# A change to a kernel

A Trainium2 kernel in raw Bass. Each change is traced through the code before it is run; then its result is given, and at the end why.

## The inputs

From the reference program:

~~~python
kernel_name = 'mk_seq_preln_d2_jaxref_r8_4b84d8'
~~~

The reference program's inputs, by name, type and shape:

~~~text
L0_attn_in_features: float32 [16, 256, 128]
L0_attn_Wq: float32 [128, 128]
L0_attn_Wk: float32 [128, 128]
L0_attn_Wv: float32 [128, 128]
L0_attn_Wo: float32 [128, 128]
L0_ffn_router_w: float32 [128, 8]
L0_ffn_router_b: float32 [8]
L0_ffn_w1: float32 [8, 128, 512]
L0_ffn_b1: float32 [8, 512]
L0_ffn_w2: float32 [8, 512, 128]
L0_ffn_b2: float32 [8, 128]
L1_attn_wq: float32 [64, 128]
L1_attn_wk: float32 [64, 128]
L1_attn_wv: float32 [64, 128]
L1_attn_wo: float32 [128, 64]
L1_ffn_w_gate: float32 [128, 8]
L1_ffn_b_gate: float32 [8]
L1_ffn_W1: float32 [8, 128, 512]
L1_ffn_b1: float32 [8, 512]
L1_ffn_W2: float32 [8, 512, 128]
L1_ffn_b2: float32 [8, 128]
~~~

## The kernel

This version passes the check below. Parts that the changes do not touch are left out, as marked.

~~~python
import concourse.bass as bass
from concourse import mybir
from concourse.alu_op_type import AluOpType as ALU
from contextlib import ExitStack
F32 = mybir.dt.float32
BF16 = mybir.dt.bfloat16
I32 = mybir.dt.int32
ACT = mybir.ActivationFunctionType
AX = mybir.AxisListType
P = 128
NSEQ, S, D = 16, 256, 128
TPS = S // P
NT = NSEQ * TPS
H, DH = 16, 8
NQ = H // 4
EPS = 1e-5
NPART = 3
KS = NPART * NPART * DH
KM = KS + NPART
MASKED = -1e30
def counts(value):
# ... lines 22 to 86 stand in the diff
        @block.vector
        def _(dve):
# ... lines 89 to 111 stand in the diff
            return ctx.enter_context(nc.sbuf_tensor(name, shape, dt))
        def sem(name):
            return ctx.enter_context(nc.semaphore(name))
        xn = sb("xn", [P, TPS, D], F32)
        xnT = [sb(f"xnT{i}", [D, S], F32) for i in range(2)]
        parts = sb("parts", [P, 2, NPART, S], BF16)
        resid = sb("resid", [P, 2, S], F32)
        mx = sb("mx", [P, TPS, H], F32)
        mres = sb("mres", [P, TPS, H], F32)
        mpad = sb("mpad", [P, TPS, P], BF16)
# ... lines 122 to 126 left out
        on = sb("on", [P, TPS, D], F32)
        onT = sb("onT", [D, S], F32)
        qst, kst, vaug = t["qst"], t["kst"], t["vaug"]
        ident, identb = t["ident"], t["identb"]
# ... lines 131 to 134 left out
        xn_ready, xnT_done, xnT_ready = sem("xn_ready"), sem("xnT_done"), sem("xnT_ready")
        qk_done, part1_ready, resid_ready = sem("qk_done"), sem("part1_ready"), sem("resid_ready")
        part2_ready, parts_ready = sem("part2_ready"), sem("parts_ready")
        parts_stored = [sem(f"parts_stored{i}") for i in range(2)]
        stack_loaded = [sem(f"stack_loaded{i}") for i in range(NB)]
        def transfers(c, r, n, k):
            return (c + (n - r)) * (k * 16 // n)
        unit_done, unit_reduced = sem("unit_done"), sem("unit_reduced")
        msplit, mparts_ready = sem("msplit"), sem("mparts_ready")
        mT_done, mT_ready, mrows_loaded = sem("mT_done"), sem("mT_ready"), sem("mrows_loaded")
        v_done, v_ready = sem("v_done"), sem("v_ready")
        scores_done, probs_ready, av_done, oT_ready = sem("scores_done"), sem("probs_ready"), sem("av_done"), sem("oT_ready")
# ... lines 147 to 152 stand in the diff
        def run(eng, body, prologue, tail):
            prologue()
            body(0, 0, s4=False)
            body(1, 1)
            with eng.Fori(0, (NSEQ - 4) // NB) as i:
                for k in range(2, 2 + NB):
                    body(i * NB + k, k % NB)
            body(NSEQ - 2, (NSEQ - 2) % NB, s1=False)
            body(NSEQ - 1, (NSEQ - 1) % NB, s1=False, s2=False)
            tail(NSEQ - 1, (NSEQ - 1) % NB)
# ... lines 163 to 168 stand in the diff
                elif c > 0:
                    pe.wait_ge(xnT_ready, c)
                for s in range(TPS):
# ... lines 172 to 177 stand in the diff
                elif c > 0:
                    pe.wait_ge(resid_ready, c)
                nc.tensor.matmul(max_ps[:, 1, 0:S], t["wq0"][:], xnT[r % 2][:], start=True, stop=True)
                nc.tensor.matmul(max_ps[:, 1, S:2 * S], t["wk0"][:], xnT[r % 2][:], start=True, stop=True).then_inc(qk_done, 1)
            def project_v(c, r, normed):
                pe.wait_ge(xnT_ready, c + 1)
                if counts(c):
                    pe.wait_ge(v_ready, c)
                if counts(normed):
                    pe.wait_ge(on_ready, normed)
                for s in range(TPS):
# ... lines 189 to 191 left out
            def unit(c, r, k, projected):
                if k == 0:
                    pe.wait_ge(stack_loaded[r], transfers(c, r, NB, LD))
# ... lines 195 to 205 left out
                nc.tensor.matmul(bank[:, :, keys - P:keys], identb[:], t["mask_qk"][:, 0:n, :],
                                 start=True, stop=False, skip_group_check=True)
# ... lines 208 to 217 left out
            def scores(c, r, u):
                if u == 0:
                    pe.wait_ge(stack_loaded[r], transfers(c, r, NB, LD))
# ... lines 221 to 227 left out
                        nc.tensor.matmul(diag, identb[:], t["mask_kq"][:, 0:2, :], start=True, stop=False, skip_group_check=True)
# ... lines 229 to 233 left out
                        nc.tensor.matmul(sc_ps[:, 2, :].rearrange("p (h q) -> p h q", q=P), identb[:], t["mask_kq"][:],
                                         start=True, stop=False, skip_group_check=True)
# ... lines 236 to 270 left out
            def transpose_on(c):
                pe.wait_ge(on_ready, c + 1)
                for s in range(TPS):
                    last = nc.tensor.transpose(mix_ps[:, 0, s * P:(s + 1) * P], on[:, s, :], ident[:])
                last.then_inc(onT_done, 1)
            def project_out(c):
                pe.wait_ge(onT_ready, c + 1)
                for s in range(TPS):
                    last = nc.tensor.matmul(mix_ps[:, 0, S + s * P:S + (s + 1) * P], onT[:, s * P:(s + 1) * P],
                                            t["wo0"][:], start=True, stop=True)
                last.then_inc(out_done, 1)
            def prologue():
# ... lines 283 to 289 stand in the diff
            def body(b, r, s1=True, s2=True, s4=True):
                before, after, later = (r - 1) % NB, (r + 1) % NB, (r + 2) % NB
                seen = b + 3 if s1 else NSEQ
                def next_units(*ks):
                    if s2:
                        for k in ks:
                            unit(b + 1, after, k, b + 2 if k < 2 else seen)
                if s4:
                    values(b - 1, before, range(12, 14))
# ... lines 299 to 341 left out
        def _(act):
# ... lines 343 to 363 left out
            def exp(c, u):
                act.wait_ge(scores_done, c * NQ + u + 1)
                if counts((c - 1) * NQ + u + 1):
                    act.wait_ge(av_done, (c - 1) * NQ + u + 1)
                nc.scalar.activation(pT[u][:], sc_ps[:].rearrange("p a s -> p (a s)"), ACT.Exp,
                                     scale=float(DH) ** -0.5).then_inc(probs_ready, 1)
            def copy_onT(c):
                act.wait_ge(onT_done, c + 1)
# ... lines 372 to 381 stand in the diff
                    copy_xT(b + 2, (r + 2) % NB)
                exp(b, 0)
                if s1:
                    first_part(b + 2, (r + 2) % NB)
                exp(b, 1)
                exp(b, 2)
                exp(b, 3)
# ... lines 389 to 396 left out
        def _(dve):
# ... lines 398 to 405 left out
            def residual(c):
                dve.wait_ge(part1_ready, c + 1)
                if counts(c):
                    dve.wait_ge(parts_ready, c)
                nc.vector.tensor_tensor(resid[:], max_ps[:, 1, :].rearrange("p (w s) -> p w s", w=2), parts[:, :, 0, :],
                                        ALU.subtract).then_inc(resid_ready, 1)
                dve.wait_ge(resid_ready, c + 1)
                nc.vector.tensor_copy(parts[:, :, 1, :], resid[:]).then_inc(part2_ready, 1)
            def take_v(c, r):
# ... lines 415 to 417 left out
                nc.vector.tensor_copy(vaug[r % 2][:, :, :, 0:DH].rearrange("p s h d -> p (s h) d"),
                                      mix_ps[:, 1, 0:S].rearrange("p (g d) -> p g d", d=DH)).then_inc(v_ready, 1)
# ... lines 420 to 429 left out
            def split_max(c):
# ... lines 431 to 433 left out
                nc.vector.tensor_scalar(mparts[:, :, 0, :], mx[:], -1.0, None, ALU.mult).then_inc(msplit, 1)
                dve.wait_ge(msplit, 3 * c + 1)
                nc.vector.scalar_tensor_tensor(out=mres[:], in0=mx[:], scalar=-1.0, in1=mparts[:, :, 0, :],
                                               op0=ALU.mult, op1=ALU.subtract).then_inc(msplit, 1)
# ... lines 438 to 440 left out
                nc.vector.tensor_tensor(mparts[:, :, 2, :], mres[:], mparts[:, :, 1, :], ALU.subtract).then_inc(mparts_ready, 1)
# ... lines 442 to 447 left out
            def normalise_o(c):
# ... lines 449 to 452 left out
                nc.vector.reciprocal(rcp[:], o[:, :, :, DH]).then_inc(rcp_ready, 1)
# ... lines 454 to 456 left out
                nc.vector.tensor_tensor(on[:].rearrange("p s (h d) -> p s h d", d=DH), o[:, :, :, 0:DH],
                                        rcp[:].unsqueeze(3).to_broadcast([P, TPS, H, DH]), ALU.mult).then_inc(on_ready, 1)
            def add_x(c):
                dve.wait_ge(out_done, c + 1)
                xs = x[:, bass.ds(c * TPS, TPS), :].rearrange("p s d -> p (s d)")
                nc.vector.tensor_tensor(xs, mix_ps[:, 0, S:2 * S], xs, ALU.add).then_inc(x_added, 1)
                dve.wait_ge(x_added, c + 1)
# ... lines 464 to 478 stand in the diff
                        for k in ks:
                            reduce_unit(b + 1, k)
                if s1:
                    normalise(b + 2)
                next_units(0, 1)
                if s4:
                    take_oT(b - 1, (r - 1) % NB, 1)
# ... lines 486 to 499 left out
                normalise_o(b)
                add_x(b)
            run(dve, body, prologue, tail)
        @block.gpsimd
        def _(pool):
            def other_parts(c):
                pool.wait_ge(part2_ready, c + 1)
# ... lines 507 to 514 stand in the diff
            run(pool, body, prologue, lambda b, r: None)
        @block.sync
        def _(sp):
            def store_parts(c, r):
                p = r % 2
                ready, readers = value(sp, c + 1), value(sp, transfers(c - 2, (r - 2) % NB, NB, LD))
                sp.wait_ge(parts_ready, ready)
                if counts(readers):
                    sp.wait_ge(stack_loaded[(r - 2) % NB], readers)
                sp.dma_start(scratch[p].rearrange("w a d h s -> (d h) (w a) s"), parts[:].rearrange("p w a s -> p (w a) s")
                             ).then_inc(parts_stored[p], 16)
            def load_stack(c, r):
                p = r % 2
                stored, read = value(sp, transfers(c, p, 2, WR)), value(sp, NQ * (c - 3))
                sp.wait_ge(parts_stored[p], stored)
                if counts(read):
                    sp.wait_ge(scores_done, read)
                for i in range(NPART):
                    rows = slice(NPART * i * DH, NPART * (i + 1) * DH)
                    sp.dma_start(kst[r][rows, :, :], scratch[p][1].rearrange("a d h s -> (a d) (h s)")).then_inc(stack_loaded[r], 16)
                for i in range(NPART):
                    for a in range(NPART):
# ... lines 537 to 545 stand in the diff
                    load_stack(b + 2, (r + 2) % NB)
            run(sp, body, prologue, lambda b, r: None)
E, FF = 8, 512
FC = FF // P
RT = 2 * P
PK = 2 * FF + FC + 1
NOWHERE = 1 << 20
GT = 4
def n_tiles(slots):
    return (slots * NT * P - E) // RT + E
def route(nc, t, slots, w):
# ... lines 557 to 560 left out
    x, mean, rstd, cst = t["x"], t["mean"], t["rstd"], t["cst"]
    rev, thr, tix = cst[:, 0:E], cst[:, E:E + 16], cst[:, E + 16:E + 16 + NTL]
    pcol, iota = cst[:, E + 16 + n_tiles(2):E + 17 + n_tiles(2)], t["iotab"]
    ones = t["tri"][:, P:2 * P]
    after = t["afterb"]
    gates, takes, goes, eidx = t["gates"], t["takes"], t["goes"], t["eidx"]
    with ExitStack() as ctx:
        def sb(name, shape, dt):
            return ctx.enter_context(nc.sbuf_tensor(f"{name}_{w}", shape, dt))
        def ps(name, shape):
            return ctx.enter_context(nc.psum_tensor(f"{name}_{w}", shape, F32))
        def sem(name):
            return ctx.enter_context(nc.semaphore(name))
# ... lines 574 to 577 left out
        at = sb("at", [P, J, NPL], BF16)
# ... lines 579 to 593 left out
        rows_stored = [sem(f"rows_stored{i}") for i in range(2)]
        xr_ready, xT_done, xT_ready = sem("xr_ready"), sem("xT_done"), sem("xT_ready")
        lg_done, counted = sem("lg_done"), sem("counted")
        gate_in, gate_exp, ordered = sem("gate_in"), sem("gate_exp"), sem("ordered")
        hot_ready, low_ready, p_ready, j_ready = sem("hot_ready"), sem("low_ready"), sem("p_ready"), sem("j_ready")
        step = sem("step")
        block = ctx.enter_context(nc.Block())
# ... lines 601 to 607 left out
        def _(dve):
# ... lines 609 to 620 left out
            def link(ins):
                done[0] += 1
                ins.then_inc(step, 1)
                dve.wait_ge(step, done[0])
# ... lines 625 to 632 left out
            dve.wait_ge(lg_done, NT // GT)
            link(nc.vector.tensor_tensor(lg[:], lg_ps[:], t[f"br{w}"][:].unsqueeze(1).to_broadcast([P, NT, E]), ALU.add))
            pick_first(lg, 0)
            if slots == 2:
# ... lines 637 to 639 left out
                nc.vector.tensor_tensor(gtmp[:, 0, :], top[:, 1, :], top[:, 0, :], ALU.subtract).then_inc(gate_in, 1)
            else:
                nc.vector.tensor_tensor(l2[:], lg[:], over_e(top[:, 0, :]), ALU.subtract).then_inc(gate_in, 1)
# ... lines 643 to 663 left out
            for j in range(0, J, JC):
                js = slice(j, j + JC)
                nc.vector.tensor_tensor(at[:, js, :], high[:, js].unsqueeze(2).to_broadcast([P, JC, NPL]),
                                        iota[:, 0:NPL].unsqueeze(1).to_broadcast([P, JC, NPL]), ALU.is_equal).then_inc(hot_ready, 1)
                nc.vector.tensor_tensor(at_low[:, js, :], low[:, js].unsqueeze(2).to_broadcast([P, JC, P]),
                                        iota[:].unsqueeze(1).to_broadcast([P, JC, P]), ALU.is_equal).then_inc(low_ready, 1)
# ... lines 670 to 690 left out
        def _(pool):
            for j in range(0, J, JC):
                js = slice(j, j + JC)
                pool.wait_ge(hot_ready, j // JC + 1)
                nc.gpsimd.tensor_tensor(at_high[:, js, 1, :], at[:, js, :], after[:, js].unsqueeze(2).to_broadcast([P, JC, NPL]),
                                        ALU.mult).then_inc(j_ready, 1)
        @block.sync
        def _(sp):
            def body(g, par):
                ready = value(sp, g + 1)
                sp.wait_ge(xr_ready, ready)
                sp.dma_start(rows_v[:, bass.ds(g * GT, GT), :], xr[par][:]).then_inc(rows_stored[par], 16)
            run(sp, body)
            for par in range(2):
                sp.wait_ge(rows_stored[par], 16 * (NT // GT // 2))
        @block.scalar
        def _(act):
            def body(g, par):
                act.wait_ge(xT_done, g + 1)
                if counts(g - 1):
                    act.wait_ge(lg_done, g - 1)
                nc.scalar.copy(xrT[par][:], xT_ps[par][:]).then_inc(xT_ready, 1)
            run(act, body)
            act.wait_ge(gate_in, 1)
            if slots == 2:
                nc.scalar.activation(gtmp[:, 1, :], gtmp[:, 0, :], ACT.Exp).then_inc(gate_exp, 1)
            else:
                nc.scalar.activation(cand[:], l2[:], ACT.Exp).then_inc(gate_exp, 1)
            for j in range(0, J, JC):
                act.wait_ge(hot_ready, j // JC + 1)
                nc.scalar.mul(at_high[:, j:j + JC, 0, :], at[:, j:j + JC, :], pcol).then_inc(p_ready, 1)
        @block.tensor
        def _(pe):
# ... lines 724 to 728 left out
                    last = nc.tensor.transpose(xT_ps[par][:, k * P:(k + 1) * P], xr[par][:, k, :], t["ident"][:])
# ... lines 730 to 746 left out
            nc.tensor.matmul(pre_ps[:].rearrange("p j e -> p (j e)"), t["before"][:],
                             pick[:].rearrange("p k t e -> p (k t e)"), start=True, stop=True)
            nc.tensor.matmul(tot_ps[:].rearrange("p j e -> p (j e)"), t["onesb"][:],
                             pick[:].rearrange("p k t e -> p (k t e)"), start=True, stop=True).then_inc(counted, 1)
# ... lines 751 to 758 left out
def experts(nc, t, slots, w, ys):
    NTL, takes, goes = n_tiles(slots), t["takes"], t["goes"]
    ident, wpack, eidx = t["ident"], t[f"wpack{w}"], t["eidx"]
    with ExitStack() as ctx:
        def sb(name, shape, n=2, dt=F32):
            return [ctx.enter_context(nc.sbuf_tensor(f"{name}{i}_{w}", shape, dt)) for i in range(n)]
        def ps(name, shape):
            return ctx.enter_context(nc.psum_tensor(f"{name}_{w}", shape, F32))
        def sem(name):
            return ctx.enter_context(nc.semaphore(name))
# ... lines 769 to 773 left out
        xt_loaded = [sem(f"xt_loaded{i}") for i in range(4)]
        y_stored = [sem(f"y_stored{i}") for i in range(2)]
        xT_done, xT_ready, w1_ready, w2_ready = sem("xT_done"), sem("xT_ready"), sem("w1_ready"), sem("w2_ready")
        take_ready = sem("take_ready")
        h_done, hT_ready, yT_done, yT_ready, y_done, y_ready = (sem("h_done"), sem("hT_ready"), sem("yT_done"),
                                                                sem("yT_ready"), sem("y_done"), sem("y_ready"))
        block = ctx.enter_context(nc.Block())
# ... lines 781 to 793 left out
        def _(pool):
            last_place = pool.to_reg(slots * NT * P - 1)
            def gather(i, r):
                free, ready = value(pool, i - 3), value(pool, i + 1)
                pool.wait_ge(t["packs_loaded"], 16)
                if counts(free):
                    pool.wait_ge(xT_done, free)
                pool.wait_ge(take_ready, ready)
                for s in range(2):
                    nc.gpsimd.indirect_dma_start(out=xt[r][:, s, :], out_offset=None, in_=t["rows"],
                                                 in_offset=bass.IndirectOffsetOnAxis(ap=take[r][:, s:s + 1], axis=0)
                                                 ).then_inc(xt_loaded[r], 16)
            def scatter(i, par):
                ready = value(pool, i + 1)
                pool.wait_ge(t["packs_loaded"], 16)
                pool.wait_ge(y_ready, ready)
                for s in range(2):
                    nc.gpsimd.indirect_dma_start(out=ys, out_offset=bass.IndirectOffsetOnAxis(ap=go[par][:, s:s + 1], axis=0),
                                                 in_=yt[par][:, s, :], in_offset=None, bounds_check=last_place,
                                                 oob_is_err=False).then_inc(y_stored[par], 16)
            for i in range(3):
                gather(i, i)
            def body(i, r):
                if has(i + 3):
                    gather(i + 3, (r + 3) % 4)
                if has(i - 2):
                    scatter(i - 2, r % 2)
            run(pool, body)
            for par in range(2):
                pool.wait_ge(y_stored[par], 32 * ((NTL + 1 - par) // 2))
        @block.vector
        def _(dve):
# ... lines 826 to 852 left out
            dve.wait_ge(t["packs_loaded"], 16 * (w + 1))
# ... lines 854 to 866 left out
        def _(act):
            def relu(i, par):
                act.wait_ge(h_done, i + 1)
                if counts(i - 1):
                    act.wait_ge(yT_done, i - 1)
                for c in range(FC):
                    last = nc.scalar.activation(hT[par][:, c, :], h_ps[par][:, c // 2, (c % 2) * RT:(c % 2 + 1) * RT],
                                                ACT.Relu, bias=w1[par][:, FF + c:FF + c + 1])
                last.then_inc(hT_ready, 1)
            def take_yT(i, par):
                act.wait_ge(yT_done, i + 1)
                if counts(i - 1):
                    act.wait_ge(y_done, i - 1)
                nc.scalar.activation(yT[par][:], yT_ps[:, 0:RT], ACT.Identity, bias=w2[par][:, FF:FF + 1]).then_inc(yT_ready, 1)
            def copy_take(i, r):
                if not isinstance(i, int) or i >= 4:
                    act.wait_ge(xt_loaded[r], gathered(i - 4, r))
                nc.scalar.copy(take[r][:], takes[:, bass.ds(i * 2, 2)]).then_inc(take_ready, 1)
            for i in range(3):
                copy_take(i, i)
            def body(i, r):
                par = r % 2
                if has(i):
                    relu(i, par)
                if has(i + 3):
                    copy_take(i + 3, (r + 3) % 4)
                if has(i - 1):
                    take_yT(i - 1, 1 - par)
            run(act, body)
        @block.tensor
        def _(pe):
# ... lines 898 to 930 left out
            def body(i, r):
                par = r % 2
                first = isinstance(i, int) and i == 0
# ... lines 934 to 944 left out
def combine(nc, t, slots, w, ys, out=None):
    x, gates = t["x"], t["gates"]
    NCH = 8
# ... lines 948 to 951 left out
    with ExitStack() as ctx:
        back = ctx.enter_context(nc.sbuf_tensor(f"back_{w}", [P, slots, NT, D], F32))
        loaded = [ctx.enter_context(nc.semaphore(f"loaded{i}")) for i in range(NCH)]
        added = [ctx.enter_context(nc.semaphore(f"added{k}")) for k in range(slots)]
        weighed, stored = ctx.enter_context(nc.semaphore("weighed")), ctx.enter_context(nc.semaphore("stored"))
        block = ctx.enter_context(nc.Block())
        @block.sync
        def _(sp):
            for c in range(NCH):
                for k in range(slots):
                    sp.dma_start(back[:, k, c * CT:(c + 1) * CT, :], ys_v[k, c]).then_inc(loaded[c], 16)
            if out is not None:
                for c in range(NCH):
                    sp.wait_ge(added[slots - 1], (c + 1) * CT)
                    sp.dma_start(out_v[c], x[:, c * CT:(c + 1) * CT, :]).then_inc(stored, 16)
                sp.wait_ge(stored, 16 * NCH)
        if slots == 2:
            @block.scalar
            def _(act):
                for j in range(NT):
                    if j % CT == 0:
                        act.wait_ge(loaded[j // CT], 16 * slots)
                    nc.scalar.mul(back[:, 0, j, :], back[:, 0, j, :], gates[:, 0, j:j + 1]).then_inc(weighed, 1)
            @block.gpsimd
            def _(pool):
                for j in range(NT):
                    pool.wait_ge(weighed, j + 1)
                    nc.gpsimd.tensor_tensor(x[:, j, :], back[:, 0, j, :], x[:, j, :], ALU.add).then_inc(added[0], 1)
        @block.vector
        def _(dve):
            for i in range(NT + 1):
                if i < NT:
                    if slots == 2:
                        dve.wait_ge(added[0], i + 1)
                    elif i % CT == 0:
                        dve.wait_ge(loaded[i // CT], 16 * slots)
                    nc.vector.scalar_tensor_tensor(out=x[:, i, :], in0=back[:, slots - 1, i, :], scalar=gates[:, slots - 1, i:i + 1],
                                                   in1=x[:, i, :], op0=ALU.mult, op1=ALU.add).then_inc(added[slots - 1], 1)
                if out is None and i > 0:
                    dve.wait_ge(added[slots - 1], i)
                    nc.vector.bn_stats(t["stats"][:, i - 1, :], x[:, i - 1, :])
DL = 64
def linear_attention(nc, t, dram):
    x, mean, rstd, ident = t["x"], t["mean"], t["rstd"], t["ident"]
    LAST = 4
    with ExitStack() as ctx:
        def sb(name, shape):
            return [ctx.enter_context(nc.sbuf_tensor(f"{name}{i}", shape, F32)) for i in range(2)]
        def ps(name, shape):
            return ctx.enter_context(nc.psum_tensor(name, shape, F32))
        def sem(name):
            return ctx.enter_context(nc.semaphore(name))
# ... lines 1004 to 1009 left out
        zeroed, xn_ready, x_done, xnT_ready = sem("zeroed"), sem("xn_ready"), sem("x_done"), sem("xnT_ready")
        qkv_done, qkv_ready, e_done, e_ready = sem("qkv_done"), sem("qkv_ready"), sem("e_done"), sem("e_ready")
        f_done, f_ready, o_done, x_added, stats_done = sem("f_done"), sem("f_ready"), sem("o_done"), sem("x_added"), sem("stats_done")
        block = ctx.enter_context(nc.Block())
# ... lines 1014 to 1024 left out
        def _(sp):
            sp.dma_start(t["wpack1"][:], dram["wpack1"]).then_inc(t["packs_loaded"], 16)
        @block.vector
        def _(dve):
            def normalise(i, r):
                if counts(i - 1):
                    dve.wait_ge(x_done, i - 1)
                for s in range(TPS):
                    k = i * TPS + s
                    last = nc.vector.tensor_scalar(xn[r % 2][:, s, :], x[:, bass.ds(k, 1), :].rearrange("p a d -> p (a d)"),
                                                   mean[:, bass.ds(k, 1)], rstd[:, bass.ds(k, 1)], ALU.subtract, ALU.mult)
                last.then_inc(xn_ready, 1)
            def add_x(i, r):
                dve.wait_ge(o_done, i + 1)
                xs = x[:, bass.ds(i * TPS, TPS), :].rearrange("p s d -> p (s d)")
                nc.vector.tensor_tensor(xs, o_ps[r % 2][:, 0:S], xs, ALU.add).then_inc(x_added, 1)
                dve.wait_ge(x_added, i + 1)
                for s in range(TPS):
                    last = nc.vector.bn_stats(t["stats"][:, bass.ds(i * TPS + s, 1), :], x[:, bass.ds(i * TPS + s, 1), :])
                last.then_inc(stats_done, 1)
            for i in range(2):
                nc.vector.memset(eT[i][:], 0.0).then_inc(zeroed, 1)
            normalise(0, 0)
            def body(i, r):
                if has(i + 1) and not (isinstance(i, int) and i + 1 >= NSEQ):
                    normalise_next(i, r)
                if has(i - 4):
                    add_x(i - 4, r)
            def normalise_next(i, r):
                normalise(i + 1, r + 1)
            run(dve, body)
        @block.scalar
        def _(act):
            act.wait_ge(zeroed, 2)
            def body(i, r):
                if has(i - 3):
# ... lines 1061 to 1064 left out
                    nc.scalar.mul(f[(r + 1) % 2][:], f_ps[0:DL, 0:D], (3.0 / DL) ** 0.5).then_inc(f_ready, 1)
# ... lines 1066 to 1088 left out
        def _(pe):
            def body(i, r):
# ... lines 1091 to 1100 left out
                if has(i - 3):
# ... lines 1102 to 1105 left out
                    nc.tensor.matmul(f_ps[:, 0:D], eT[q][:], t["wo1"][:], start=True, stop=True).then_inc(f_done, 1)
# ... lines 1107 to 1120 left out
                    nc.tensor.matmul(qkv_ps[q][0:DL, 0:S], t["wq1"][:], xnT[q][:], start=True, stop=True)
# ... lines 1122 to 1125 left out
                if has(i):
                    pe.wait_ge(xn_ready, i + 1)
                    if counts(i):
                        pe.wait_ge(xnT_ready, i)
                    for s in range(TPS):
                        last = nc.tensor.transpose(x_ps[:, s * P:(s + 1) * P], xn[p][:, s, :], ident[:])
                    last.then_inc(x_done, 1)
            run(pe, body)
def program(nc, dram):
    ys = nc.dram_tensor("expert_rows", (2 * NT * P, D), F32).ap()
# ... lines 1136 to 1141 stand in the diff
        alloc(ctx, ("x", [P, NT, D], F32), ("stats", [P, NT, 6], F32), ("mean", [P, NT], F32), ("rstd", [P, NT], F32),
              ("ntmp", [P, 5, NT], F32), ("eps", [P, 1], F32), ("ident", [P, P], F32), ("identb", [P, P], BF16),
              ("wr0", [D, E], F32), ("br0", [P, E], F32), ("wr1", [D, E], F32), ("br1", [P, E], F32),
              ("cst", [P, E + 17 + n_tiles(2) + P], F32), ("iotab", [P, P], BF16),
              ("afterb", [P, P], BF16), ("tri", [P, 2 * P], F32), ("before", [P, P], BF16), ("onesb", [P, P], BF16),
              ("wq1", [D, DL], F32), ("wkv1", [D, 2 * DL], F32), ("wo1", [DL, D], F32),
              ("gates", [P, 2, NT], F32), ("takes", [P, 2 * n_tiles(2)], I32), ("goes", [P, 2 * n_tiles(2)], I32),
              ("eidx", [P, n_tiles(2)], I32),
              ("wpack0", [P, E, PK], F32))
        with ExitStack() as c1:
            alloc(c1, ("wq0", [D, D], F32), ("wk0", [D, D], F32), ("wv0", [D, D], F32), ("wo0", [D, D], F32),
                  ("mask_qk", [P, 4, P], BF16), ("mask_kq", [P, 4, P], BF16))
# ... lines 1154 to 1170 stand in the diff
def kernel(**inputs):
    import numpy as _np
    import concourse.bacc as _bacc
    from concourse.bass_utils import run_bass_kernel_spmd as _run
    def lay(a):
        return _np.ascontiguousarray(a)
    def by_feature(w):
        return lay(w.reshape(H, DH, D).transpose(2, 1, 0).reshape(D, D))
# ... lines 1179 to 1188 left out
    arrays = {
# ... lines 1190 to 1198 left out
        "cst": lay(_np.concatenate([shape_constants, _np.arange(P)[:, None], _np.tile(_np.arange(P), (P, 1))], axis=1).astype(_np.float32)),
        "tri": lay(_np.concatenate([_np.triu(_np.ones((P, P), _np.float32), 1), _np.ones((P, P), _np.float32)], axis=1)),
    }
    dram = {k: nc.dram_tensor(f"in_{k}", a.shape, mybir.dt.from_np(a.dtype), kind="ExternalInput").ap() for k, a in arrays.items()}
    dram["out"] = nc.dram_tensor("out_x", (NT * P, D), F32, kind="ExternalOutput").ap()
# ... lines 1204 to 1206 left out
~~~

## The check

Each version is built for the chip and then run in the instruction-level simulator with its race detector on. The run must end, and the outputs must be finite and agree with the reference within bounds. A version can fail by a data race, a semaphore race, a deadlock, NaN or inf, wrong values, a read of memory that it has not written, or a refusal by the build. The simulator fills memory that was never written with NaN and refuses most reads of bytes that still belong to an earlier tile.

## Change 1, to the kernel above

~~~diff
--- before.py
+++ after.py
@@ -22,65 +22,9 @@
     return not isinstance(value, int) or value > 0
 def value(eng, v):
     return v if isinstance(v, int) else eng.to_reg(v)
-def load_inputs(nc, t, dram):
+def norm_scales(nc, t, n):
     with ExitStack() as ctx:
-        loaded = ctx.enter_context(nc.semaphore("loaded"))
-        iota_base = ctx.enter_context(nc.semaphore("iota_base"))
-        zeroed = ctx.enter_context(nc.semaphore("zeroed"))
-        x_loaded = [ctx.enter_context(nc.semaphore(f"x_loaded{i}")) for i in range(2)]
-        block = ctx.enter_context(nc.Block())
-        @block.sync
-        def _(sp):
-            n = 0
-            for half in range(2):
-                tiles = slice(half * NT // 2, (half + 1) * NT // 2)
-                sp.dma_start(t["x"][:, tiles, :], dram["x"].rearrange("(t p) d -> p t d", p=P)[:, tiles, :]).then_inc(x_loaded[half], 16)
-            for name in ("wq0", "wk0", "wv0", "wo0", "wr0", "wr1", "wq1", "wkv1", "wo1", "cst", "tri"):
-                sp.dma_start(t[name][:], dram[name]).then_inc(loaded, 16)
-                n += 1
-            for name in ("br0", "br1"):
-                sp.dma_start(t[name][:], dram[name].to_broadcast([P, E])).then_inc(loaded, 16)
-                n += 1
-            sp.wait_ge(loaded, 16 * n)
-            sp.dma_start(t["wpack0"][:], dram["wpack0"]).then_inc(t["packs_loaded"], 16)
-        @block.gpsimd
-        def _(pool):
-            nc.gpsimd.memset(t["ident"][:], 0.0).then_inc(iota_base, 1)
-            nc.gpsimd.memset(t["identb"][:], 0.0).then_inc(iota_base, 1)
-            nc.gpsimd.memset(t["mask_qk"][:], 0.0).then_inc(iota_base, 1)
-            nc.gpsimd.memset(t["mask_kq"][:], 0.0).then_inc(iota_base, 1)
-            pool.wait_ge(iota_base, 4)
-            for name in ("ident", "identb"):
-                nc.gpsimd.affine_select(out=t[name][:], in_=t[name][:], compare_op=ALU.not_equal, fill=1.0,
-                                        base=0, pattern=[[-1, P]], channel_multiplier=1).then_inc(iota_base, 1)
-            nc.gpsimd.affine_select(out=t["mask_qk"][:], in_=t["mask_qk"][:], compare_op=ALU.is_ge, fill=MASKED,
-                                    base=0, pattern=[[0, 4], [-1, P]], channel_multiplier=1).then_inc(iota_base, 1)
-            nc.gpsimd.affine_select(out=t["mask_kq"][:], in_=t["mask_kq"][:], compare_op=ALU.is_ge, fill=MASKED,
-                                    base=0, pattern=[[0, 4], [1, P]], channel_multiplier=-1).then_inc(iota_base, 1)
-            pool.wait_ge(iota_base, 8)
-            for kst in t["kst"]:
-                nc.gpsimd.memset(kst[64:96, :, :], 1.0)
-        @block.vector
-        def _(dve):
-            for n, vaug in enumerate(t["vaug"]):
-                nc.vector.memset(vaug[:], 0.0).then_inc(zeroed, 1)
-                dve.wait_ge(zeroed, n + 1)
-                nc.vector.memset(vaug[:, :, :, DH:DH + 1], 1.0)
-            nc.vector.memset(t["eps"][:], EPS)
-            for half in range(2):
-                dve.wait_ge(x_loaded[half], 16)
-                for i in range(half * NT // 2, (half + 1) * NT // 2):
-                    nc.vector.bn_stats(t["stats"][:, i, :], t["x"][:, i, :])
-            dve.wait_ge(loaded, 16 * 13)
-            nc.vector.tensor_copy(t["before"][:], t["tri"][:, 0:P])
-            nc.vector.tensor_copy(t["onesb"][:], t["tri"][:, P:2 * P])
-            nc.vector.tensor_copy(t["iotab"][:], t["cst"][:, E + 17 + n_tiles(2):])
-            nc.vector.tensor_scalar(t["afterb"][:], t["cst"][:, E + 17 + n_tiles(2):], 1.0, None, ALU.add)
-def norm_scales(nc, t):
-    with ExitStack() as ctx:
-        step = ctx.enter_context(nc.semaphore("norm_step"))
-        var_ready = ctx.enter_context(nc.semaphore("var_ready"))
-        std_ready = ctx.enter_context(nc.semaphore("std_ready"))
+        step, var_ready, std_ready = t["norm_step"], t["norm_var_ready"], t["norm_std_ready"]
         block = ctx.enter_context(nc.Block())
         stats, mean, rstd, tmp = t["stats"], t["mean"], t["rstd"], t["ntmp"]
         me, m2e, mo, m2o = stats[:, :, 1], stats[:, :, 2], stats[:, :, 4], stats[:, :, 5]
@@ -89,23 +33,24 @@
             nc.vector.tensor_tensor(mean[:], me, mo, ALU.add)
             nc.vector.tensor_tensor(tmp[:, 0, :], me, mo, ALU.subtract)
             nc.vector.tensor_tensor(tmp[:, 1, :], m2e, m2o, ALU.add).then_inc(step, 1)
-            dve.wait_ge(step, 1)
+            dve.wait_ge(step, 2 * n + 1)
             nc.vector.tensor_scalar(mean[:], mean[:], 0.5, None, ALU.mult)
             nc.vector.scalar_tensor_tensor(out=tmp[:, 2, :], in0=tmp[:, 0, :], scalar=0.25, in1=tmp[:, 0, :],
                                            op0=ALU.mult, op1=ALU.mult).then_inc(step, 1)
-            dve.wait_ge(step, 2)
+            dve.wait_ge(step, 2 * n + 2)
             nc.vector.scalar_tensor_tensor(out=tmp[:, 3, :], in0=tmp[:, 1, :], scalar=1.0 / D, in1=tmp[:, 2, :],
                                            op0=ALU.mult, op1=ALU.add).then_inc(var_ready, 1)
-            dve.wait_ge(std_ready, 1)
+            dve.wait_ge(std_ready, n + 1)
             nc.vector.reciprocal(rstd[:], tmp[:, 4, :])
         @block.scalar
         def _(act):
-            act.wait_ge(var_ready, 1)
+            act.wait_ge(var_ready, n + 1)
             nc.scalar.activation(tmp[:, 4, :], tmp[:, 3, :], ACT.Sqrt, bias=t["eps"][:]).then_inc(std_ready, 1)
-def causal_attention(nc, t, scratch):
+def causal_attention(nc, t, dram, scratch):
     NU = 12
     NB = 4
     WR, LD = 1, NPART + NPART * NPART
+    EARLY = 2 * TPS
     x, mean, rstd = t["x"], t["mean"], t["rstd"]
     with ExitStack() as ctx:
         def sb(name, shape, dt):
@@ -147,6 +92,10 @@
         o_done, rcp_ready, on_ready = sem("o_done"), sem("rcp_ready"), sem("on_ready")
         onT_done, onT_ready, out_done, x_added = sem("onT_done"), sem("onT_ready"), sem("out_done"), sem("x_added")
         stats_done = sem("stats_done")
+        x_early, x_rest, wqk_loaded, wvo_loaded, consts_loaded = sem("x_early"), sem("x_rest"), sem("wqk_loaded"), sem("wvo_loaded"), sem("consts_loaded")
+        blank, ident_ready, masks_ready, ones_ready, vaug_ready = sem("blank"), sem("ident_ready"), sem("masks_ready"), sem("ones_ready"), sem("vaug_ready")
+        scaling, var_ready, std_ready, scaled = sem("scaling"), sem("var_ready"), sem("std_ready"), sem("scaled")
+        stats, ntmp = t["stats"], t["ntmp"]
         def unit_heads(k):
             return (0, 4 * k, 4) if k < 4 else (1, 2 * (k - 4), 2)
         block = ctx.enter_context(nc.Block())
@@ -163,6 +112,8 @@
         @block.tensor
         def _(pe):
             def transpose_x(c, r, reduced):
+                if isinstance(c, int) and c == 0:
+                    pe.wait_ge(ident_ready, 2)
                 pe.wait_ge(xn_ready, c + 1)
                 if reduced is not None:
                     pe.wait_ge(unit_reduced, reduced)
@@ -172,6 +123,8 @@
                     last = nc.tensor.transpose(max_ps[:, 0, s * P:(s + 1) * P], xn[:, s, :], ident[:])
                 last.then_inc(xnT_done, 1)
             def project_qk(c, r, reduced):
+                if isinstance(c, int) and c == 0:
+                    pe.wait_ge(wqk_loaded, 32)
                 pe.wait_ge(xnT_ready, c + 1)
                 if reduced is not None:
                     pe.wait_ge(unit_reduced, reduced)
@@ -283,7 +236,9 @@
                 for c in range(2):
                     transpose_x(c, c, None)
                     project_qk(c, c, None)
+                pe.wait_ge(wvo_loaded, 32)
                 project_v(0, 0, 0)
+                pe.wait_ge(masks_ready, 2)
                 for k in range(NU):
                     unit(0, 0, k, 2)
                 transpose_max(0)
@@ -372,10 +327,16 @@
                 if counts(c):
                     act.wait_ge(out_done, c)
                 nc.scalar.copy(onT[:], mix_ps[:, 0, 0:S]).then_inc(onT_ready, 1)
+            def standard_deviations(n, tiles):
+                act.wait_ge(var_ready, n)
+                nc.scalar.activation(ntmp[:, 4, tiles], ntmp[:, 3, tiles], ACT.Sqrt, bias=t["eps"][:]).then_inc(std_ready, 1)
             def prologue():
+                standard_deviations(1, slice(0, EARLY))
                 for c in range(2):
                     copy_xT(c, c)
                     first_part(c, c)
+                standard_deviations(2, slice(EARLY, NT))
+                act.wait_ge(ones_ready, NB)
                 copy_mT(0, 0)
             def body(b, r, s1=True, s2=True, s4=True):
                 if s1:
@@ -464,15 +425,50 @@
                 for s in range(TPS):
                     last = nc.vector.bn_stats(t["stats"][:, bass.ds(c * TPS + s, 1), :], x[:, bass.ds(c * TPS + s, 1), :])
                 last.then_inc(stats_done, 1)
+            def scales(n, first, end):
+                ts = slice(first, end)
+                me, m2e, mo, m2o = stats[:, ts, 1], stats[:, ts, 2], stats[:, ts, 4], stats[:, ts, 5]
+                for i in range(first, end):
+                    last = nc.vector.bn_stats(stats[:, i, :], x[:, i, :])
+                last.then_inc(scaling, 1)
+                dve.wait_ge(scaling, 4 * n - 3)
+                nc.vector.tensor_tensor(mean[:, ts], me, mo, ALU.add)
+                nc.vector.tensor_tensor(ntmp[:, 0, ts], me, mo, ALU.subtract)
+                nc.vector.tensor_tensor(ntmp[:, 1, ts], m2e, m2o, ALU.add).then_inc(scaling, 1)
+                dve.wait_ge(scaling, 4 * n - 2)
+                nc.vector.tensor_scalar(mean[:, ts], mean[:, ts], 0.5, None, ALU.mult)
+                nc.vector.scalar_tensor_tensor(out=ntmp[:, 2, ts], in0=ntmp[:, 0, ts], scalar=0.25, in1=ntmp[:, 0, ts],
+                                               op0=ALU.mult, op1=ALU.mult).then_inc(scaling, 1)
+                dve.wait_ge(scaling, 4 * n - 1)
+                nc.vector.scalar_tensor_tensor(out=ntmp[:, 3, ts], in0=ntmp[:, 1, ts], scalar=1.0 / D, in1=ntmp[:, 2, ts],
+                                               op0=ALU.mult, op1=ALU.add).then_inc(var_ready, 1)
+                dve.wait_ge(std_ready, n)
+                nc.vector.reciprocal(rstd[:, ts], ntmp[:, 4, ts]).then_inc(scaling, 1)
+                dve.wait_ge(scaling, 4 * n)
             def prologue():
+                nc.vector.memset(t["eps"][:], EPS)
                 nc.vector.memset(mpad[:], 0.0)
+                dve.wait_ge(x_early, 16)
+                scales(1, 0, EARLY)
                 for c in range(2):
                     normalise(c)
                     residual(c)
+                for va in vaug:
+                    nc.vector.memset(va[:], 0.0).then_inc(vaug_ready, 1)
+                dve.wait_ge(vaug_ready, 2)
+                for va in vaug:
+                    nc.vector.memset(va[:, :, :, DH:DH + 1], 1.0).then_inc(vaug_ready, 1)
                 take_v(0, 0)
+                dve.wait_ge(x_rest, 16)
+                scales(2, EARLY, NT)
                 for k in range(NU):
                     reduce_unit(0, k)
                 split_max(0)
+                dve.wait_ge(consts_loaded, 16 * 9)
+                nc.vector.tensor_copy(t["before"][:], t["tri"][:, 0:P])
+                nc.vector.tensor_copy(t["onesb"][:], t["tri"][:, P:2 * P])
+                nc.vector.tensor_copy(t["iotab"][:], t["cst"][:, E + 17 + n_tiles(2):])
+                nc.vector.tensor_scalar(t["afterb"][:], t["cst"][:, E + 17 + n_tiles(2):], 1.0, None, ALU.add)
             def body(b, r, s1=True, s2=True, s4=True):
                 def next_units(*ks):
                     if s2:
@@ -507,8 +503,25 @@
                 nc.gpsimd.tensor_tensor(parts[:, :, 2, :], resid[:], parts[:, :, 1, :],
                                         ALU.subtract).then_inc(parts_ready, 1)
             def prologue():
-                other_parts(0)
-                other_parts(1)
+                nc.gpsimd.memset(t["ident"][:], 0.0).then_inc(blank, 1)
+                nc.gpsimd.memset(t["identb"][:], 0.0).then_inc(blank, 1)
+                nc.gpsimd.memset(t["mask_qk"][:], 0.0).then_inc(blank, 1)
+                nc.gpsimd.memset(t["mask_kq"][:], 0.0).then_inc(blank, 1)
+                pool.wait_ge(blank, 4)
+                for name in ("ident", "identb"):
+                    nc.gpsimd.affine_select(out=t[name][:], in_=t[name][:], compare_op=ALU.not_equal, fill=1.0,
+                                            base=0, pattern=[[-1, P]], channel_multiplier=1).then_inc(ident_ready, 1)
+                nc.gpsimd.affine_select(out=t["mask_qk"][:], in_=t["mask_qk"][:], compare_op=ALU.is_ge, fill=MASKED,
+                                        base=0, pattern=[[0, 4], [-1, P]], channel_multiplier=1).then_inc(masks_ready, 1)
+                nc.gpsimd.affine_select(out=t["mask_kq"][:], in_=t["mask_kq"][:], compare_op=ALU.is_ge, fill=MASKED,
+                                        base=0, pattern=[[0, 4], [1, P]], channel_multiplier=-1).then_inc(masks_ready, 1)
+                pool.wait_ge(masks_ready, 2)
+                for c in range(NB):
+                    nc.gpsimd.memset(kst[c][64:96, :, :], 1.0).then_inc(ones_ready, 1)
+                    if c < 2:
+                        pool.wait_ge(ones_ready, c + 1)
+                        other_parts(c)
+                        pool.wait_ge(parts_ready, c + 1)
             def body(b, r, s1=True, s2=True, s4=True):
                 if s1:
                     other_parts(b + 2)
@@ -537,9 +550,23 @@
                         rows = slice((NPART * i + a) * DH, (NPART * i + a + 1) * DH)
                         sp.dma_start(qst[r][rows, :, :], scratch[p][0, i].rearrange("d h s -> d (h s)")).then_inc(stack_loaded[r], 16)
             def prologue():
+                xv = dram["x"].rearrange("(t p) d -> p t d", p=P)
+                sp.dma_start(x[:, 0:EARLY, :], xv[:, 0:EARLY, :]).then_inc(x_early, 16)
+                for name in ("wq0", "wk0"):
+                    sp.dma_start(t[name][:], dram[name]).then_inc(wqk_loaded, 16)
+                for name in ("wv0", "wo0"):
+                    sp.dma_start(t[name][:], dram[name]).then_inc(wvo_loaded, 16)
+                sp.dma_start(x[:, EARLY:NT, :], xv[:, EARLY:NT, :]).then_inc(x_rest, 16)
                 for c in range(2):
                     store_parts(c, c)
+                    sp.wait_ge(ones_ready, c + 1)
                     load_stack(c, c)
+                for name in ("wr0", "wr1", "wq1", "wkv1", "wo1", "cst", "tri"):
+                    sp.dma_start(t[name][:], dram[name]).then_inc(consts_loaded, 16)
+                for name in ("br0", "br1"):
+                    sp.dma_start(t[name][:], dram[name].to_broadcast([P, E])).then_inc(consts_loaded, 16)
+                sp.dma_start(t["wpack0"][:], dram["wpack0"]).then_inc(t["packs_loaded"], 16)
+                sp.wait_ge(ones_ready, NB)
             def body(b, r, s1=True, s2=True, s4=True):
                 if s1:
                     store_parts(b + 2, (r + 2) % NB)
@@ -1136,6 +1163,8 @@
     scratch = [nc.dram_tensor(f"parts_scratch{i}", (2, NPART, DH, H, S), BF16).ap() for i in range(2)]
     with ExitStack() as ctx:
         t = {"rows": nc.dram_tensor("normed_rows", (NT * P, D), F32).ap(), "packs_loaded": ctx.enter_context(nc.semaphore("packs_loaded"))}
+        for name in ("norm_step", "norm_var_ready", "norm_std_ready"):
+            t[name] = ctx.enter_context(nc.semaphore(name))
         def alloc(c, *named):
             for name, shape, dt in named:
                 t[name] = c.enter_context(nc.sbuf_tensor(name, shape, dt))
@@ -1154,17 +1183,15 @@
             t["qst"] = [c1.enter_context(nc.sbuf_tensor(f"qst{i}", [P, H, S], BF16)) for i in range(4)]
             t["kst"] = [c1.enter_context(nc.sbuf_tensor(f"kst{i}", [P, H, S], BF16)) for i in range(4)]
             t["vaug"] = [c1.enter_context(nc.sbuf_tensor(f"vaug{i}", [P, TPS, H, 32], F32)) for i in range(2)]
-            load_inputs(nc, t, dram)
-            norm_scales(nc, t)
-            causal_attention(nc, t, scratch)
+            causal_attention(nc, t, dram, scratch)
         alloc(ctx, ("wpack1", [P, E, PK], F32))
-        norm_scales(nc, t)
+        norm_scales(nc, t, 0)
         route(nc, t, 2, 0)
         experts(nc, t, 2, 0, ys)
         combine(nc, t, 2, 0, ys)
-        norm_scales(nc, t)
+        norm_scales(nc, t, 1)
         linear_attention(nc, t, dram)
-        norm_scales(nc, t)
+        norm_scales(nc, t, 2)
         route(nc, t, 1, 1)
         experts(nc, t, 1, 1, ys)
         combine(nc, t, 1, 1, ys, dram["out"])
~~~

### Trace

1. Hunks in order.
   - `load_inputs` is removed: loads, masks, ones, `vaug`, `eps`, statistics and bf16 constants.
   - `norm_scales(nc, t, n)` uses three persistent semaphores with thresholds scaled by `n`.
   - `causal_attention` takes `dram`, sets `EARLY = 4` and makes 14 semaphores.
   - PE gains waits on `ident_ready`, `wqk_loaded`, `wvo_loaded` and `masks_ready`.
   - ACT gains `standard_deviations` twice and `act.wait_ge(ones_ready, NB)`.
   - DVE gains `scales` twice, the memsets of `eps` and `vaug`, and the four constant copies.
   - Pool gains identities, masks and `kst` ones, interleaved with `other_parts`.
   - SP gains every load, plus ones waits.
   - `program` drops two calls and passes `n` = 0, 1, 2.

2. Persistent norm semaphores. Each call increments `step` twice, `var_ready` once, `std_ready` once. Call 0 waits for step 1, 2; call 1 for 3, 4; call 2 for 5, 6. `var_ready` and `std_ready` are waited for at 1, 2, 3. Each wait equals the total issued so far. `packs_loaded`, waited for at `16 * (w + 1)`, shows that a semaphore kept in `t` carries its count across blocks. The counts agree.

3. `scales` on DVE, n = 1, tiles 0 to 3. Increments of `scaling`: last `bn_stats` (1), `ntmp[:, 1]` (2), `ntmp[:, 2]` (3), `reciprocal` (4). Waits: 4n-3 = 1, 2, 3, 4. For n = 2: 5, 6, 7, 8. `mean` halving reads the add from before increment 2, after the wait for 2. `ntmp[:, 3]` reads rows 1 and 2 after wait 3. Rows of `ntmp` for ACT: `act.wait_ge(var_ready, n)` precedes the Sqrt, and `std_ready` precedes `reciprocal`. The Trainium skill warns in its VectorE page that a same-engine read-after-write needs a semaphore; every such pair here has one. `rstd` then feeds `normalise` as a scalar only after the wait for 4.

4. Is `eps` written before ACT reads it as bias? The memset is the first DVE instruction, without an increment; `var_ready` rises on a much later DVE instruction behind several DVE waits. The PSUM page states that the VectorE queue is strict FIFO, and the VectorE page that the next op starts only after the pipe empties, so `act.wait_ge(var_ready, n)` covers it.

5. Which tiles does `normalise` need, and when? Chunks 0 and 1 read tiles 0 to 3, exactly `EARLY = 2 * TPS`. Chunk 2 is first normalised in `body(0)`, after `scales(2, 4, 32)` and its wait for 8. `x_early` at 16 covers tiles 0:4 and `x_rest` at 16 covers 4:32; each semaphore has one DMA. `add_x` overwrites `x` and `stats` only in the body and the tail, on DVE, later than both. No read precedes its data.

6. Is `scales(2)` part of a cycle? DVE waits for `std_ready` 2, which ACT gives after `first_part(1)`. ACT needs `qk_done` 2, which comes from PE's second `project_qk`; PE needs `xnT_ready` 2 and `resid_ready` 1. DVE has issued `normalise(1)` and `residual(1)` before `scales(2)`. `first_part`'s own waits are in omitted lines; a wait for the store of chunk 0 would need SP's `store_parts(0)`, which needs `parts_ready` 1 from Pool.
   Pool reaches `other_parts(0)` after masks and one memset, waiting only on its own counts and `part2_ready` 1. It goes on to chunk 1 once `parts_ready` is 1, its own increment. `residual(1)` wants that same 1. `take_v(0, 0)` before `scales(2)` wants PE's `project_v`, which now waits for `wvo_loaded` 32, issued by SP before any SP wait. The chain runs forward.

7. SP order: `x_early`, two QK weights, two VO weights, `x_rest`, then `store_parts(0)` waiting `parts_ready` 1, `ones_ready` 1, `load_stack(0)`, then the same for 1. `stored` for c = 1 is `transfers(1, 1, 2, 1)` = (1+1)·8 = 16, matching one store. `read` is negative and skipped. Pool raises `ones_ready` to 1 before `other_parts(0)` and to 2 before `other_parts(1)`, so neither wait closes a loop with `parts_ready`.

8. Do memsets of `kst[c][64:96]` collide with the stack loads into rows 0 to 71? Rows 64 to 71 overlap. For c = 0 and 1, `sp.wait_ge(ones_ready, c + 1)` stands between `store_parts` and `load_stack`. For 2 and 3, `sp.wait_ge(ones_ready, NB)` ends the prologue, before `body(0)` loads slot 2. PE reads rows 72 to 74 only behind `stack_loaded`, itself behind these waits. ACT waits for 4 before `copy_mT`, whose target is in omitted lines. Pool gives the fourth increment after `other_parts(1)`, which needs nothing from ACT past `first_part(1)`.

9. PE operands. First `ident` read: `transpose_x(0)` after `ident_ready` 2, which includes `identb`. `wq0`, `wk0`: `wqk_loaded` 32, two DMAs in full, the only safe count by the DMA page. `wv0`, `wo0`: `wvo_loaded` 32 before `project_v(0)`; `project_out` is later. Masks: `masks_ready` 2 before the first `unit`. The in-place selects on Pool follow `pool.wait_ge(blank, 4)`, which the GPSIMD page's warning asks for.

10. `vaug`: two zero memsets give `vaug_ready` 2, waited for; the ones go to column DH and `take_v` to columns 0:DH, disjoint. PE's read of V must be behind `v_ready`, raised by DVE after the memsets in FIFO order; the `values` lines are not printed. The unprinted wait is not altered by any hunk.

11. Constants: seven plus two DMAs = 9, and DVE waits `16 * 9`, then copies from `tri` and `cst`. These DMAs are issued after `load_stack(1)`, which needs nothing from DVE beyond `residual(1)`; DVE's wait cannot hold up its own supplier. Other readers of `wr0`, `cst` and the rest come in later blocks. `wpack0` is outside `c1`'s memory and is awaited by `packs_loaded`.

12. Names: `qst, kst, vaug`, `ident, identb` are bound in the function; `scaled` is unused. The new names `var_ready`, `std_ready` no longer meet those of `norm_scales`, now prefixed `norm_`. No tensor is added, so space does not grow. PSUM writers and readers keep their earlier waits.

13. Weighing: no fault was found in the printed lines. The riskiest new access is the Pool memset of `kst[c][64:96]` against the DMA into rows 64 to 71, closed by `sp.wait_ge(ones_ready, c + 1)` and `sp.wait_ge(ones_ready, NB)`. Next is the bias read of `eps`, closed by `var_ready`. The remaining doubt sits in omitted waits of `copy_mT`, `first_part` and `values`. The forecast is that the version should pass.

Verdict before the run: it passes the check (chance of passing: 86 in 100).

### Result

The version passed the check. It also gave the right result on a Trainium2 chip.

## Why change 1 passed

A near version failed with a data race:

~~~text
RaceCondition: Serialization hazard (Pool instruction with Q7 core 4 writing SBUF partitions 64-79 then Pool instruction with Q7 core 0 writing SBUF partitions 64-79): the earlier instruction is Pool instruction #13 and engine Pool is only synchronized with Pool instructions through #8 when the current instruction issues; two Q7 cores both reading, or both writing, the same 16 SBUF partitions at the same time can corrupt data and hang the Pool engine (seen on trn2 hardware). Make the Pool engine wait for the earlier instruction's completion before it issues the current one.
Earlier instruction:
[cut]
~~~

From that version to this one (the hunks that bear on the fault; 4 others are left out):

~~~diff
--- before.py
+++ after.py
@@ -518,8 +516,11 @@
                 nc.gpsimd.affine_select(out=t["mask_kq"][:], in_=t["mask_kq"][:], compare_op=ALU.is_ge, fill=MASKED,
                                         base=0, pattern=[[0, 4], [1, P]], channel_multiplier=-1).then_inc(masks_ready, 1)
+                pool.wait_ge(masks_ready, 2)
                 for c in range(NB):
                     nc.gpsimd.memset(kst[c][64:96, :, :], 1.0).then_inc(ones_ready, 1)
                     if c < 2:
+                        pool.wait_ge(ones_ready, c + 1)
                         other_parts(c)
+                        pool.wait_ge(parts_ready, c + 1)
             def body(b, r, s1=True, s2=True, s4=True):
                 if s1:
~~~

The easiest place to break was the merged Pool prologue. `nc.gpsimd.memset(kst[c][64:96, :, :], 1.0)` starts at partition 64, so its Q7 core 0 writes partitions 64-79. The mask `affine_select` and the `tensor_tensor` of `other_parts` start at partition 0 and use core 4 there.

The rule comes from the message: two cores writing the same 16 partitions with no wait between them can corrupt data and hang the Pool engine. The GPSIMD page supplies the premise that program order does not synchronise the cores. Different destination tensors do not help.

The near version lacked three waits. The pair "core 4 ... then ... core 0" is likely the `mask_kq` select followed by the memset of `kst[0]`; the message names neither. Here `pool.wait_ge(masks_ready, 2)` separates them. `pool.wait_ge(ones_ready, c + 1)` separates each of the first two memsets from `other_parts(c)`, and `pool.wait_ge(parts_ready, c + 1)` separates `other_parts(c)` from the next memset.

The last two memsets meet `other_parts(2)` only through `part2_ready`, likely by way of `act.wait_ge(ones_ready, NB)` ahead of ACT's `first_part(2)`, whose lines are left out. In the kernel before the change, `pool.wait_ge(iota_base, 8)` stood before these memsets.

The trace in hindsight. The forecast was right, but no step closed the real risk: step 8 tested the `kst` memsets against DMA, PE and ACT but not against other Pool instructions, and step 9 applied the Pool warning only to the selects behind `blank`. The three Pool waits that prevent the near failure were never tied to Q7 cores. Steps 7 and 8 did close the DMA ordering soundly.

Step 4 is false in "the next op starts only after the pipe empties": the VectorE page adds that a next op that is not held starts earlier. The several DVE waits before `var_ready` leave its finding standing.

Step 9 is false in "which the GPSIMD page's warning asks for": the warning is about partitions that a different core wrote, and the blank memsets and the selects all start at partition 0, so each core reads only what it wrote itself.

Steps 6, 8 and 10 rested on left-out lines of `first_part`, `copy_mT` and `values`. The simulator pass settles those doubts for the simulator, and the separate chip run gave the right result.

To carry over. When Pool instructions with different start partitions are brought next to each other, work out which Q7 core touches each group of 16 partitions, and look for a Pool wait on the earlier one's completion even when the tensors differ.
